# A change to a kernel

A Trainium2 kernel in raw Bass for eight cores. Each change is traced through the code before it is run; then its result is given, and at the end why.

## The inputs

From the reference program:

~~~python
kernel_name = 'mk_hybrid_d1_jaxref_1024_1efda0'
~~~

The reference program's inputs, by name, type and shape, before any split over the cores:

~~~text
L0_attn_a_z: float32 [8, 2048, 1024]
L0_attn_a_wq: float32 [1024, 64]
L0_attn_a_wk: float32 [1024, 64]
L0_attn_a_wv: float32 [1024, 64]
L0_attn_a_fcq_w: float32 [64, 1024]
L0_attn_a_fcq_b: float32 [1024]
L0_attn_a_fck_w: float32 [64, 1024]
L0_attn_a_fck_b: float32 [1024]
L0_attn_a_fcv_w: float32 [64, 1024]
L0_attn_a_fcv_b: float32 [1024]
L0_attn_a_fco_w: float32 [1024, 1024]
L0_attn_a_fco_b: float32 [1024]
L0_attn_b_w_qkv: float32 [1024, 3072]
L0_attn_b_w_proj: float32 [1024, 1024]
L0_attn_b_b_proj: float32 [1024]
L0_ffn_w1: float32 [1024, 4096]
L0_ffn_b1: float32 [4096]
L0_ffn_w2: float32 [4096, 1024]
L0_ffn_b2: float32 [1024]
~~~

## The kernel

This version passes the check below. Parts that the changes do not touch are left out, as marked.

~~~python
import numpy as np
from contextlib import ExitStack
import concourse.bass as bass
import concourse.mybir as mybir
F32 = mybir.dt.float32
BF16 = mybir.dt.bfloat16
AF = mybir.ActivationFunctionType
ALU = mybir.AluOpType
AX = mybir.AxisListType
T = 2048
D = 1024
QW = 512
NT = 4
KC = 16
NPAIR = 8
EPS = 1e-5
DOWN_A, DOWN_B = 52, 42
NSLOT = 6
VW = 192
def prologue():
    for c in range(8):
        yield "prep", 1, 0, c
    yield "stat", 1, 0
    for t in range(NT):
        for c in range(3):
            yield "apply", 1, t, c
        if t + 1 < NT:
            for c in range(8):
                yield "prep", 1, t + 1, c
        for c in range(3, 8):
            yield "apply", 1, t, c
        if t + 1 < NT:
            yield "stat", 1, t + 1
        yield "zqk", t
        yield "zv", t
        yield "ka", 0, t
        if t:
            yield "kan", 0, t - 1
    yield "kan", 0, NT - 1
    yield "qa", 0, 0
    yield "qan", 0, 0
def ka_units(c):
    for t in range(NT):
        yield "ka", c, t
        if t:
            yield "kan", c, t - 1
    yield "kan", c, NT - 1
    yield "qa", 0, c
    yield "qan", 0, c
def kb_units(t, lo=0, hi=8):
    for c in range(lo, hi):
        yield "kb", t, c
        if c >= 3:
            yield "kbn", t, c - 3
    if hi == 8:
        for c in range(5, 8):
            yield "kbn", t, c
def qb_units(t):
    for c in range(8):
        yield "qb", t, c, 0
        yield "qb", t, c, 1
        if c >= 2:
            yield "qbn", t, c - 2
    yield "qbn", t, 6
    yield "qbn", t, 7
    if t:
        yield "ebb", t
def down_units(u, lo, hi):
    for i in range(lo, hi):
        yield "down", u, i // 8, i % 8
        if u < NT and i % 8 == 7:
            yield "prep", 3, u, i // 8
def spread(slots, lo, hi, units):
    units = list(units)
    n = len(units)
    for i, un in enumerate(units):
        slots[lo + i * (hi - lo) // n].append(un)
def next_q(slots, u):
    if u < 3:
        for c in range(7):
            slots[8 * c + 10].append(("qa", u + 1, c))
            slots[8 * c + 12].append(("qan", u + 1, c))
    if u and u <= 3:
        slots[2].insert(0, ("qa", u, 7))
        slots[3].insert(0, ("qan", u, 7))
def fill_first():
    s = [[] for _ in range(64)]
    for c in range(1, 8):
        spread(s, 8 * c - 8, 8 * c - 2, ka_units(c))
    spread(s, 1, 60, (("fvo", c, h) for c in range(8) for h in range(2)))
    s[61].append(("abias",))
    next_q(s, 0)
    return s
COST = {"proj": 8, "up": 8, "kb": 8, "vb": 8, "down": 4, "qb": 4, "stat": 16}
def level(slots, parts):
    todo = [(lo, un) for lo, units in parts for un in units]
    cost = [COST.get(un[0], 0) for lo, un in todo]
    i = 0
    for g in range(64):
        share = sum(cost[i:]) / (64 - g)
        done = 0
        while i < len(todo) and todo[i][0] <= g and (
                g == 63 or done + cost[i] / 2 <= share or not cost[i]):
            slots[g].append(todo[i][1])
            done += cost[i]
            i += 1
def proj_units(u, old=None):
    for e in range(8):
        if old is not None:
            yield "apply", 3, old, e
        yield "proj", u, e
        yield "prep", 2, u, e
def applies_with(u, units):
    units = list(units)
    for c in range(8):
        yield from units[c * len(units) // 8:(c + 1) * len(units) // 8]
        yield "apply", 2, u, c
def fill_a(v):
    u = v - 1
    s = [[] for _ in range(64)]
    parts = []
    if u:
        parts.append((0, down_units(u - 1, DOWN_A, 64)))
        parts.append((0, [("stat", 3, u - 1)]))
        parts.append((3, proj_units(u, u - 1)))
        parts.append((6, [("stat", 2, u)]))
        parts.append((6, applies_with(u, kb_units(u - 1))))
        parts.append((6, (("vb", u - 1, i) for i in range(8))))
    else:
        parts.append((3, proj_units(u)))
        parts.append((10, [("stat", 2, u)]))
        parts.append((12, (("apply", 2, u, c) for c in range(8))))
    parts.append((15, (("up", u, i) for i in range(32))))
    if u == 1:
        parts.append((15, qb_units(0)))
    parts.append((15, down_units(u, 0, DOWN_A)))
    level(s, parts)
    next_q(s, v)
    return s
def between():
    yield from down_units(2, DOWN_A, 64)
    yield "stat", 3, 2
    yield from proj_units(3, 2)
    yield from kb_units(2, 0, 4)
    yield "stat", 2, 3
    yield from applies_with(3, kb_units(2, 4, 8))
    for i in range(4):
        yield "vb", 2, i
    for i in range(32):
        yield "up", 3, i
    yield from down_units(3, 0, 64)
    yield "vb", 2, 4
    yield "vb", 2, 5
    yield "stat", 3, 3
    yield "vb", 2, 6
    yield "vb", 2, 7
    for c in range(8):
        yield "apply", 3, 3, c
    yield from kb_units(3)
    for i in range(8):
        yield "vb", 3, i
    yield "bstart",
def fill_b(v):
    u = v - 1
    s = [[] for _ in range(64)]
    if u < 4:
        spread(s, 0, 21, qb_units(1))
        spread(s, 21, 42, qb_units(2))
        spread(s, 42, 62, qb_units(3))
        return s
    parts = []
    carry = list(down_units(u - 1, DOWN_B, 64)) if u > 4 else []
    parts.append((0, carry[:8]))
    parts.append((3 if u > 4 else 2, proj_units(u)))
    parts.append((8, [("stat", 2, u)]))
    parts.append((8, applies_with(u, carry[8:])))
    parts.append((13, (("up", u, i) for i in range(32))))
    parts.append((13, down_units(u, 0, DOWN_B)))
    level(s, parts)
    return s
def tail():
    u = 7
    yield "rcp", 63, 0
    yield "rcp", 63, 1
    yield "nrm", 63
    yield from down_units(6, DOWN_B, 50)
    yield from proj_units(u)
    yield from down_units(6, 50, 56)
    yield "stat", 2, u
    yield from applies_with(u, down_units(6, 56, 64))
    for i in range(32):
        yield "up", u, i
    yield from down_units(u, 0, 64)
def order_of_work():
    yield from prologue()
    for u in range(8):
        slots = fill_first() if u == 0 else fill_a(u) if u < 4 else fill_b(u)
        for g in range(64):
            yield "att", u, g // 8, g % 8
            p = 8 * u + g // 8 - 1
            if p >= 0 and p != 31 and g % 8 < 2:
                yield "rcp", p, g % 8
            first = u > 0 and u != 4 and g // 8 == 1
            if p >= 0 and p != 31 and g % 8 == 2 and not first:
                yield "nrm", p
            yield from slots[g]
            if first and g % 8 == 5:
                yield "nrm", p
        if u == 3:
            yield "rcp", 31, 0
            yield "rcp", 31, 1
            yield "nrm", 31
            yield from between()
    yield from tail()
NORMS = ("kan", "qan", "kbn", "qbn")
def build():
    nc = bass.Bass("TRN2", target_bir_lowering=False)
    xt_d = nc.dram_tensor("xt", [NT, 128, 4096], F32, kind="ExternalInput").ap()
    wqk_d = nc.dram_tensor("wqk", [128, 1024], F32, kind="ExternalInput").ap()
    wv_d = nc.dram_tensor("wv", [128, 512], F32, kind="ExternalInput").ap()
    fcqk_d = nc.dram_tensor("fcqk", [128, 1024], F32, kind="ExternalInput").ap()
    fcvt_d = nc.dram_tensor("fcvt", [128, 512], F32, kind="ExternalInput").ap()
    fco_d = nc.dram_tensor("fco", [4, 128, 2048], F32, kind="ExternalInput").ap()
    wproj_d = nc.dram_tensor("wproj", [4, 128, 2048], F32, kind="ExternalInput").ap()
    wqkv_d = nc.dram_tensor("wqkv", [12, 128, 2048], F32, kind="ExternalInput").ap()
    w1_d = nc.dram_tensor("w1", [16, 128, 2048], F32, kind="ExternalInput").ap()
    w2_d = nc.dram_tensor("w2", [16, 128, 2048], F32, kind="ExternalInput").ap()
    bias_d = nc.dram_tensor("biascols", [128, 80], F32, kind="ExternalInput").ap()
    yT = nc.dram_tensor("yT", [D, T], F32, kind="ExternalOutput").ap()
    wqkv_b = nc.dram_tensor("wqkv_b", [12, 128, 2048], BF16, kind="Internal").ap()
    w1_b = nc.dram_tensor("w1_b", [16, 128, 2048], BF16, kind="Internal").ap()
    w2_b = nc.dram_tensor("w2_b", [16, 128, 2048], BF16, kind="Internal").ap()
    ka_h = nc.dram_tensor("ka_h", [8, 128, T], BF16, kind="Internal").ap()
    kb_h = nc.dram_tensor("kb_h", [8, 128, T], BF16, kind="Internal").ap()
    vb_h = nc.dram_tensor("vb_h", [8, 128, KC * VW], BF16, kind="Internal").ap()
    qb_h = nc.dram_tensor("qb_h", [4, 8, 128, QW], BF16, kind="Internal").ap()
    xs_h = nc.dram_tensor("xs_h", [4, 128, 4096], F32, kind="Internal").ap()
    xn_h = nc.dram_tensor("xn_h", [128, 4096], BF16, kind="Internal").ap()
    work = list(order_of_work())
    with ExitStack() as ctx:
        def sbt(nm, shp, dt):
            return ctx.enter_context(nc.sbuf_tensor(nm, shp, dt))
        def pst(nm, shp, dt):
            return ctx.enter_context(nc.psum_tensor(nm, shp, dt))
        def sem(nm):
            return ctx.enter_context(nc.semaphore(nm))
        XR = sbt("XR", [128, 2 * 4096], F32)
        HF = sbt("HID", [128, 8192], F32)
        WR = sbt("WR", [128, NSLOT * 2048], BF16)
        PRJ = sbt("PRJ", [128, 8192], BF16)
        XN = sbt("XN", [128, 4096], BF16)
        XN3 = sbt("XN3", [128, 4096], BF16)
        XSQ = sbt("XSQ", [128, 4096], BF16)
        OT = sbt("OT", [128, 4096], BF16)
        PB = sbt("PB", [128, 4 * 1024], BF16)
        QT = sbt("QT", [128, 4096], BF16)
        ST = sbt("ST", [128, 4096], BF16)
        KB = sbt("KB", [128, 3 * 2048], BF16)
        VR = sbt("VR", [128, 2 * KC * VW], BF16)
        MEAN = sbt("MEAN", [128, 512], F32)
        RSTD = sbt("RSTD", [128, 512], F32)
        TMP = sbt("TMP", [128, 1024], F32)
        ZC = sbt("ZC", [128, 512], F32)
        OC = sbt("OC", [128, 1024], F32)
        NSQ = sbt("NSQ", [128, 3072], BF16)
# ... lines 266 to 269 left out
        RCOL = sbt("RCOL", [128, 4], F32)
        epsb = sbt("epsb", [128, 1], F32)
        BV = sbt("BV", [128, 16], BF16)
        BVF = sbt("BVF", [128, 8], F32)
        ABIAS = sbt("ABIAS", [128, 8], F32)
        KM = sbt("KM", [128, 32], F32)
        KX = sbt("KX", [128, 8], F32)
        KMB = sbt("KMB", [128, 32], F32)
        KXB = sbt("KXB", [128, 8], F32)
        QXA = sbt("QXA", [128, 32], F32)
        QX = sbt("QX", [128, 32], F32)
        EB = sbt("EB", [128, 16], F32)
        EBB = sbt("EBB", [128, 32], F32)
        S0 = pst("S0", [128, 1024], F32)
        S1 = pst("S1", [128, 1024], F32)
        SB = (S0, S1)
        PO = pst("PO", [128, 1024], F32)
        F0 = pst("F0", [128, 512], F32)
        F1 = pst("F1", [128, 512], F32)
        FB = (F0, F1)
        QK64 = VR[:, 0:2048]
        FCQK = VR[:, 2048:3072]
        VL = VR[:, KC * VW:2 * KC * VW]
        WQK = XN3[:, 0:1024]
        WV = XN3[:, 1024:1536]
        FCV = XN3[:, 2048:3072]
        HID = HF[:, :].bitcast(BF16)
        def scale1(t):
            return (RSTD if t % 2 == 0 else MEAN)[:, :]
        def mean1(t):
            return SB[t % 2][:, 0:512]
        def square1(t):
            return PO[:, 0:512]
        def b_col(base, c):
            return bcols[:, base + c:base + c + 1]
        def xtile(u):
            if u in (-2, -1):
                return HF[:, (u + 2) * 4096:(u + 2) * 4096 + 4096]
            return XR[:, (u % 2) * 4096:(u % 2) * 4096 + 4096]
        def xch(ln, c):
            k, u = ln
            v = u - 4 if k == 1 and u >= 2 else u
            return xtile(v)[:, c * 512:c * 512 + 512]
        def xnch(ln, c):
            k, u = ln
            if k == 1:
                base = XN if u % 2 == 0 else OT
            else:
                base = XN if k == 2 or u == 3 else XN3
            return base[:, c * 512:c * 512 + 512]
        def chunk(buf, c, n=512):
            return buf[:, c * n:c * n + n]
        def kbuf(p):
            return KB[:, (p % 3) * 2048:(p % 3) * 2048 + 2048]
        def vbuf(p):
            return VR[:, (p % 2) * KC * VW:(p % 2 + 1) * KC * VW]
        def v_parts(buf):
            return buf.rearrange("p (k x d) -> p k x d", x=3, d=64)
        def otile(u, c):
            return OT[:, c * 512:c * 512 + 512]
        bank_of, turn_of = {}, {}
        turns = [0, 0]
        open_bank, last_bank = None, 1
        def take(key, b):
            bank_of[key], turn_of[key] = b, turns[b]
            turns[b] += 1
        for un in work:
            kind = un[0]
            if kind in ("att", "prep", "apply", "bstart", "rcp", "nrm", "ebb"):
                continue
            if un[:2] == ("stat", 1):
                continue
            if kind == "stat":
                for j in range(2):
                    b = 1 - open_bank if open_bank is not None else 1 - last_bank
                    take(un + (j,), b)
                    last_bank = b
                continue
            if kind in ("down", "qb"):
                key = un[:3]
                if un[3] == 0:
# ... lines 351 to 361 left out
        norm_no, norm_list = {}, {"a": [], "b": []}
        for un in work:
# ... lines 364 to 367 left out
        st_no, st_before, st_last = {}, {}, {}
        for un in work:
# ... lines 370 to 375 left out
        for un in work:
# ... lines 377 to 384 left out
        for un in work:
# ... lines 386 to 401 left out
        def block(name):
            o = (block_no[name] % NSLOT) * 2048
            return WR[:, o:o + 2048]
# ... lines 405 to 421 left out
        s_pv = sem("pv_done")
        s_oz = sem("oz_copied")
        s_zs = sem("sums_shifted")
        s_vo = sem("ones_in_dram")
# ... lines 426 to 438 left out
        s_nsq = [sem("norm_sq%d" % i) for i in range(6)]
# ... lines 440 to 448 left out
        s_st = [sem("st_spilled%d" % c) for c in range(8)]
        s_sv = [sem("v_spilled_half%d" % c) for c in range(8)]
        def nslot(kind, i):
            return 2 + i % 4 if kind[1] == "b" else i % 2
        def nturn(kind, i):
            return i // (4 if kind[1] == "b" else 2) + 1
        def full(key):
            return s_full[bank_of[key]], turn_of[key] + 1
        def freed(key):
            return s_free[bank_of[key]], turn_of[key] + 1
        def bank(key):
            return FB[bank_of[key]]
        def k_loads(p):
            return p // 3 + 1 - (3, 3, 2)[p % 3]
        def v_loads(p):
            return (p - 32) // 2 + 1
        def pe_take(pe, key):
            if turn_of[key]:
                pe.wait_ge(s_free[bank_of[key]], turn_of[key])
            return FB[bank_of[key]]
        def pe_block(pe, name):
            if name[0] == "fco":
                pe.wait_ge(s_fco, 16 * 4)
            else:
                n = block_no[name]
                pe.wait_ge(s_w[n % NSLOT],
                           16 * (n // NSLOT) + (0 if n % NSLOT < 4 else 16))
            return block(name)
        def pe_scores(pe, s):
            p, kc = s // 16, s % 16
            u, c = p // 8, p % 8
            if kc == 0:
# ... lines 481 to 484 left out
                if u < 4:
                    pe.wait_ge(*freed(("qa", u, c)))
                else:
                    pe.wait_ge(s_ql[c], 16 * (u - 3))
# ... lines 489 to 497 left out
        def pe_values(pe, s):
# ... lines 499 to 510 left out
            pe.matmul(PO[:, 512:1024], v[:, 64:192], pb[:, 512:1024], start=first,
                      stop=last).then_inc(s_pv, 1)
        def pe_program(pe):
            pe.wait_ge(s_const, 6)
            for un in work:
# ... lines 516 to 595 left out
                elif kind in NORMS:
                    i = norm_no[un]
                    ps = pe_take(pe, un)
                    pe.wait_ge(s_nsq[nslot(un[0], i)], nturn(un[0], i))
                    pe.matmul(ps[:, :], ones[:, :], chunk(NSQ, nslot(un[0], i)), start=True,
                              stop=True).then_inc(s_full[bank_of[un]], 1)
# ... lines 602 to 645 left out
                elif kind == "qb":
# ... lines 647 to 659 left out
                    if q == 1:
                        t.then_inc(s_full[bank_of[un[:3]]], 1)
                elif kind == "vb":
                    t0, h, j = un[1], un[2] // 4, un[2] % 4
                    w = (pe_block(pe, ("vb", t0, h, 0)), pe_block(pe, ("vb", t0, h, 1)))
                    ps = pe_take(pe, un)
                    for dc in range(8):
# ... lines 667 to 671 left out
                    t.then_inc(s_full[bank_of[un]], 1)
                elif kind == "up":
                    u, uc = un[1:]
                    w = pe_block(pe, ("up", u, uc // 2))
                    ps = pe_take(pe, un)
                    for dc in range(8):
# ... lines 678 to 682 left out
                    t.then_inc(s_full[bank_of[un]], 1)
                elif kind == "down":
                    u, e, q = un[1:]
                    if q == 0:
                        pe_take(pe, un[:3])
                        if e == 0:
                            pe.wait_ge(*freed(("up", u, 30)))
                            pe.wait_ge(*freed(("up", u, 31)))
                    ps = bank(un[:3])
                    if q % 4 == 0:
                        pe_block(pe, ("down", u, e, q // 4))
                    w = block(("down", u, e, q // 4))
                    for uc in range(4 * q, 4 * q + 4):
                        o = (uc % 16) * 128
# ... lines 697 to 700 left out
        def act_exp(act, s):
# ... lines 702 to 706 left out
            if s >= 4:
                act.wait_ge(s_pv, s - 3)
            act.wait_ge(s_s, s + 1)
            col = (u % 2) * 8 + c if u < 4 else (u - 4) * 8 + c
# ... lines 711 to 713 left out
        def act_program(act):
            act.dma_start(xtile(0)[:, 2048:4096], xt_d[0][:, 2048:4096]).then_inc(s_x[0], 16)
            act.wait_ge(s_const, 6)
            for un in work:
                kind = un[0]
                if kind == "att":
                    s = 2 * (64 * un[1] + 8 * un[2] + un[3])
                    if s in (0, 512):
                        act_exp(act, s)
                        act_exp(act, s + 1)
                    if s + 2 not in (512, 1024):
                        act_exp(act, s + 2)
                        act_exp(act, s + 3)
                    if un[1] == 0 and un[3] == 2:
                        c = un[2]
                        act.wait_ge(*freed(("ka", c, 3)))
                        act.dma_start(ka_h[c], kbuf(c)).then_inc(s_ka[c], 16)
                elif un[:2] == ("prep", 1):
                    t0, c = un[2:]
                    if c == 0:
# ... lines 734 to 736 left out
                    act.activation(chunk(XSQ, c), xch((1, t0), c),
                                   AF.Square).then_inc(s_sq, 1)
                elif kind == "prep":
                    ln, c = un[1:3], un[3]
                    n = ln_no[ln]
                    act.wait_ge(*freed(("proj" if ln[0] == 2 else "down", ln[1], c)))
                    if c == 0 and n == 0:
                        act.wait_ge(s_m1, 8)
                    if c == 0 and n:
                        prev = [k for k, v in ln_no.items() if v == n - 1][0]
                        act.wait_ge(*full(("stat",) + prev + (1,)))
                    if c == 0 and ln == (2, 4):
                        act.wait_ge(*full(("qb", 1, 7)))
                    act.activation(chunk(XSQ, c), xch(ln, c),
                                   AF.Square).then_inc(s_sq, 1)
                elif un[:2] == ("stat", 1):
                    t0 = un[2]
                    act.wait_ge(s_m1, 2 * t0 + 1)
# ... lines 755 to 757 left out
                    act.activation(scale1(t0), mean1(t0), AF.Square).then_inc(s_v1, 1)
                elif un[:2] == ("apply", 1) and un[3] == 2:
                    t0 = un[2]
                    act.wait_ge(s_v1, 2 * t0 + 2)
# ... lines 762 to 764 left out
                    act.activation(scale1(t0), scale1(t0), AF.Exp,
                                   scale=-0.5).then_inc(s_l1, 1)
                elif kind == "stat":
                    n = ln_no[un[1:]]
                    act.wait_ge(*freed(un + (1,)))
# ... lines 770 to 780 left out
                                   AF.Identity).then_inc(s_rk, 1)
                    act.wait_ge(s_rk, 5 * t0 + 1)
                    for j in range(4):
                        t = act.activation(v_parts(VL)[:, 4 * t0 + j, 0, :],
                                           bank(un)[:, 64 * j:64 * j + 64], AF.Identity,
                                           scale=RCOL[:, j:j + 1])
                        t.then_inc(s_rk if j < 3 else s_free[bank_of[un]], 1)
                    act.wait_ge(s_rk, 5 * t0 + 4)
                    act.wait_ge(*freed(un))
                    k = slice(4 * t0, 4 * t0 + 4)
                    act.activation(v_parts(VL)[:, k, 2, :], v_parts(VL)[:, k, 0, :],
                                   AF.Identity).then_inc(s_rk, 1)
                elif kind == "kb" or kind == "qb" and un[3] == 1:
                    t0, c = un[1:3]
                    i = norm_no[kind + "n", t0, c]
                    act.wait_ge(*freed(un[:3]))
                    if i >= 4:
                        act.wait_ge(*full(norm_list["b"][i - 4]))
                    act.activation(chunk(NSQ, nslot(un[0], i)), chunk(ST, c),
                                   AF.Square).then_inc(
                        s_nsq[nslot(un[0], i)], 1)
                elif kind == "vb":
                    t0, i = un[1:]
                    act.wait_ge(*full(un))
                    act.wait_ge(s_st[i], 16 * st_no[un])
                    act.activation(chunk(ST, i), bank(un)[:, :],
                                   AF.Identity).then_inc(s_free[bank_of[un]], 1)
                elif kind == "up":
                    u, uc = un[1:]
                    act.wait_ge(*full(un))
                    if uc == 0 and u:
                        act.wait_ge(*full(("down", u - 1, 7)))
                    act.activation(chunk(HID, uc), bank(un)[:, :], AF.Gelu,
                                   bias=b_col(48, uc)).then_inc(s_free[bank_of[un]], 1)
        def dve_resid(dve, key, u, e, bias):
            dve.wait_ge(*full(key))
            x = xtile(u)[:, e * 512:e * 512 + 512]
            dve.scalar_tensor_tensor(x, bank(key)[:, :], bias, x, ALU.add,
                                     ALU.add).then_inc(s_free[bank_of[key]], 1)
        def dve_program(dve):
            dve.memset(ones[:, :], 1.0).then_inc(s_const, 1)
# ... lines 822 to 838 left out
            for un in work:
                kind = un[0]
                if kind == "att":
                    u, c, d = un[1:]
                    p = 8 * u + c
                    if d < 7:
                        continue
                    dve.wait_ge(s_pv, 16 * p + 16)
                    if p:
                        dve.wait_ge(s_ot, 2 * p)
# ... lines 849 to 859 left out
                elif kind == "nrm":
# ... lines 861 to 863 left out
                    if c == 0 and u:
                        dve.wait_ge(*full(("proj", u - 1, 7)))
                    if p == 0:
                        dve.wait_ge(*full(("zv", 3)))
# ... lines 868 to 870 left out
                    dve.tensor_mul(o[64:128, :], OC[64:128, 512:1024],
                                   ZC[64:128, :]).then_inc(s_ot, 1)
                elif kind == "prep":
                    ln, c = un[1:3], un[3]
                    if ln[0] == 1:
# ... lines 876 to 879 left out
                    else:
                        dve.wait_ge(*freed(("proj" if ln[0] == 2 else "down", ln[1], c)))
                        if c == 0 and (ln[0] == 2 and ln[1] or ln == (3, 3)):
                            v = ln[1] - 1 if ln[0] == 2 else 3
                            dve.wait_ge(*full(("up", v, 31)))
                        if c == 0 and ln == (2, 4):
                            dve.wait_ge(*full(("qb", 3, 7)))
                        if c == 0 and ln == (2, 0):
                            dve.wait_ge(*full(("zv", 2)))
                        if c == 0 and ln == (3, 0):
                            dve.wait_ge(*full(("zv", 3)))
                        if c == 0 and ln == (3, 1):
                            dve.wait_ge(*full(("qb", 0, 7)))
                        if c == 0 and ln == (3, 2):
                            dve.wait_ge(*full(("vb", 1, 7)))
                            dve.wait_ge(s_xn[0], 16)
                    dve.tensor_copy(xnch(ln, c), xch(ln, c)).then_inc(s_xb, 1)
                elif un[:2] == ("stat", 1):
                    continue
                elif un[:2] == ("apply", 1):
                    t0, c = un[2:]
                    if c == 0:
# ... lines 902 to 908 left out
                elif kind == "zqk":
                    dve.wait_ge(*full(un))
                    dve.wait_ge(s_l1, 2 * un[1] + 2)
                    dve.tensor_mul(chunk(QK64, un[1]), bank(un)[:, :],
                                   scale1(un[1])).then_inc(s_free[bank_of[un]], 1)
                elif kind == "stat":
                    n = ln_no[un[1:]]
                    if n == 0:
# ... lines 917 to 929 left out
                    dve.scalar_tensor_tensor(RSTD[:, :], bank(k1)[:, :], 1.0 / D,
                                             RSTD[:, :], ALU.mult,
                                             ALU.subtract).then_inc(
                                                 s_free[bank_of[k1]], 1)
                elif kind == "apply":
                    ln, c = un[1:3], un[3]
                    n = ln_no[ln]
                    if c == 0:
                        dve.wait_ge(s_lx, 2 * n + 2)
                    tmp = chunk(TMP, c % 2)
                    if c >= 2 or n:
                        dve.wait_ge(s_ap, 16 * n + 2 * c - 2)
                    dve.tensor_sub(tmp, xch(ln, c), MEAN[:, :]).then_inc(s_ap, 1)
                    dve.wait_ge(s_ap, 16 * n + 2 * c + 1)
                    dve.tensor_mul(xnch(ln, c), tmp, RSTD[:, :]).then_inc(s_ap, 1)
                elif kind == "ka":
# ... lines 946 to 953 left out
                    dve.wait_ge(*freed(un))
                    i = norm_no["kan", c, t0]
                    if i >= 2:
                        dve.wait_ge(*full(norm_list[un[0][1]][i - 2]))
                    dve.tensor_mul(chunk(NSQ, nslot(un[0], i)), kt, kt).then_inc(
                        s_nsq[nslot(un[0], i)], 1)
                elif kind == "qa":
                    u, c = un[1:]
                    dve.wait_ge(*full(un))
# ... lines 963 to 967 left out
                    dve.wait_ge(*freed(un))
                    i = norm_no["qan", u, c]
                    if i >= 2:
                        dve.wait_ge(*full(norm_list[un[0][1]][i - 2]))
                    dve.tensor_mul(chunk(NSQ, nslot(un[0], i)), qt, qt).then_inc(
                        s_nsq[nslot(un[0], i)], 1)
                elif kind in ("kan", "kbn"):
                    c, t0 = un[1:] if kind == "kan" else un[:0:-1]
                    dve.wait_ge(*full(un))
                    km = (KM if kind == "kan" else KMB)[:, 4 * c + t0:4 * c + t0 + 1]
                    dve.reduce_max(km, bank(un)[:, :], axis=AX.X).then_inc(s_free[bank_of[un]], 1)
                    if kind == "kan" and t0 == 3:
                        dve.wait_ge(*freed(un))
                        dve.wait_ge(*freed(("kan", c, 2)))
                        dve.reduce_max(KX[:, c:c + 1], KM[:, 4 * c:4 * c + 4],
                                       axis=AX.X).then_inc(s_kx, 1)
                elif kind in ("qan", "qbn"):
                    t0, c = un[1:]
                    col = 8 * t0 + c
# ... lines 987 to 1003 left out
                elif kind == "abias":
# ... lines 1005 to 1009 left out
                    dve.tensor_add(ABIAS[:, :], ABIAS[:, :],
                                   bcols[:, 24:32]).then_inc(s_bv, 1)
                elif kind == "proj":
                    u, e = un[1:]
                    if e == 0:
# ... lines 1015 to 1020 left out
                    dve_resid(dve, un, u, e,
                              ABIAS[:, e:e + 1] if u < 4 else b_col(32, e))
                elif kind == "down":
                    u, e, q = un[1:]
                    if q == 7:
                        if e == 0:
                            dve.wait_ge(s_ap, 16 * ln_no[2, u] + 16)
                        dve_resid(dve, un[:3], u, e, b_col(40, e))
                elif kind == "kb" or kind == "qb" and un[3] == 1:
                    key, c = un[:3], un[2]
                    dve.wait_ge(*full(key))
                    if st_no[key]:
                        dve.wait_ge(s_st[c], 16 * st_no[key])
                        old = st_before[key]
                        if old[0] == "vb":
                            dve.wait_ge(s_sv[c], 16 * (old[1] + 1))
                        else:
                            i = norm_no[old[0] + "n", old[1], c]
                            dve.wait_ge(s_nsq[nslot("kb", i)], nturn("kb", i))
                    dve.tensor_copy(chunk(ST, c), bank(key)[:, :]).then_inc(
                        s_free[bank_of[key]], 1)
                elif kind == "ebb":
                    t0 = un[1]
                    o = slice(8 * t0, 8 * t0 + 8)
                    dve.wait_ge(*freed(("qbn", t0, 6)))
                    dve.wait_ge(*freed(("qbn", t0, 7)))
                    dve.scalar_tensor_tensor(EBB[:, o], QX[:, o], -1.0 / 16.0,
                                             KXB[:, :], ALU.mult,
                                             ALU.add).then_inc(s_ebb, 1)
                elif kind == "bstart":
                    dve.wait_ge(*freed(("kbn", 3, 6)))
                    dve.wait_ge(*freed(("kbn", 3, 7)))
                    dve.reduce_max(KXB[:, :], KMB[:, :].rearrange(
                        "p (c t) -> p c t", t=4), axis=AX.X).then_inc(s_kx, 1)
# ... lines 1055 to 1061 left out
        def sp_program(sp):
            sp.dma_start(bcols[:, :], bias_d).then_inc(s_bias, 16)
            sp.dma_start(xtile(0)[:, 0:2048], xt_d[0][:, 0:2048]).then_inc(s_x[0], 16)
            for t in range(1, NT):
                sp.wait_ge(s_x[t - 1], 32)
                for h in range(2):
                    o = slice(2048 * h, 2048 * h + 2048)
                    sp.dma_start(xtile(t if t < 2 else t - 4)[:, o],
                                 xt_d[t][:, o]).then_inc(s_x[t], 16)
            copied = {"up": 0, "down": 0, "kb": 0}
            for n, name in enumerate(blocks):
                kind = name[0]
                if kind == "fco":
                    continue
                if kind == "up":
                    src = w1_b[name[2]]
                    if name[1] == 0 and name[2] == 0:
                        sp.wait_ge(s_c1, 16 * 16)
                elif kind == "down":
                    src = w2_b[2 * name[2] + name[3]]
                    if name[1] == 0 and name[2] % 2 == 0 and name[3] == 0:
                        sp.wait_ge(s_c2[name[2] // 2], 16 * 4)
                else:
                    if kind == "kb" and name[1:] == (0, 0):
                        sp.wait_ge(s_cq, 16 * 12)
                    src = wqkv_b[{"kb": 0, "vb": 4, "qb": 8}[kind]
                                 + (2 * name[2] + name[3] if kind == "vb" else name[2])]
                if n >= NSLOT:
                    sp.wait_ge(*full(last_user[n - NSLOT]))
# ... lines 1091 to 1093 left out
        def gp_program(gp):
# ... lines 1095 to 1104 left out
            for un in work:
                kind = un[0]
                if un == ("zv", 2):
                    gp.wait_ge(s_x[3], 32)
                    for i in range(4):
                        gp.dma_start(WR[:, i * 2048:i * 2048 + 2048],
                                     fco_d[i]).then_inc(s_fco, 16)
                if un[:2] == ("prep", 1) and un[2]:
                    t0, c = un[2:]
                    if c == 0:
# ... lines 1115 to 1118 left out
                if kind == "att":
                    u, c, d = un[1:]
                    p = 8 * u + c
                    gp_copy(gp, 64 * u + 8 * c + d)
                    if d == 0 and (8 <= p + 2 < 32 or p + 2 >= 34) and p + 2 < 64:
                        gp_load_k(gp, p + 2)
                    if d == 1 and p >= 32 and p + 1 < 64:
                        gp.wait_ge(s_pv, 16 * p)
                        gp_load_v(gp, p + 1)
                    if d == 1 and 24 <= p - 1 < 56 and p != 32:
                        gp_load_q(gp, p - 1)
                elif kind == "kb":
                    t0, c = un[1:]
                    gp.wait_ge(*freed(un))
                    gp.dma_start(kb_h[c][:, t0 * 512:t0 * 512 + 512],
                                 chunk(ST, c)).then_inc(s_st[c], 16)
                elif kind == "qb" and un[3] == 1:
                    t0, c = un[1:3]
                    gp.wait_ge(*freed(un[:3]))
                    gp.dma_start(qb_h[t0, c], chunk(ST, c)).then_inc(s_st[c], 16)
                elif kind == "vb":
                    t0, h, j = un[1], un[2] // 4, un[2] % 4
                    gp.wait_ge(*freed(un))
                    kc = 4 * t0 + j
                    v = vb_h[4 * h:4 * h + 4, :, kc * VW:kc * VW + VW].rearrange(
                        "c p d -> p c d")
                    st = chunk(ST, un[2]).rearrange("p (c d) -> p c d", c=4)
                    gp.dma_start(v[:, :, 0:64], st[:, :, 0:64]).then_inc(s_sv[un[2]], 16)
                    gp.dma_start(v[:, :, 128:192],
                                 st[:, :, 64:128]).then_inc(s_st[un[2]], 16)
                elif kind == "apply" and un[1] == 3 and un[3] == 7:
                    t0 = un[2]
                    gp.wait_ge(s_ap, 16 * ln_no[3, t0] + 16)
                    if t0 == 1:
                        gp.dma_start(xn_h, XN3[:, :]).then_inc(s_xn[0], 16)
                    gp.dma_start(xs_h[t0], xtile(t0)).then_inc(s_xs[t0 % 2], 16)
                    gp.wait_ge(s_xs[t0 % 2], 16 * (t0 // 2) + 16)
                    if t0 < 2:
                        gp.dma_start(xtile(t0), xt_d[t0 + 2]).then_inc(s_xl[t0], 16)
                    else:
                        gp.dma_start(xtile(t0), xs_h[t0 - 2]).then_inc(s_xl[t0 - 2], 16)
                elif kind == "proj" and un[1:] == (3, 7):
                    gp.wait_ge(*full(un))
                    for i in range(4):
                        gp.dma_start(PRJ[:, i * 2048:i * 2048 + 2048],
                                     wproj_d[i]).then_inc(s_prj, 16)
                elif kind == "bstart":
                    for c in range(8):
                        gp.wait_ge(s_st[c], 16 * (st_no["vb", 3, c] + 1))
                        gp.wait_ge(s_sv[c], 16 * 4)
                    gp_load_k(gp, 32)
                    gp.wait_ge(s_vo, 16 * 8)
                    gp.wait_ge(s_pv, 512)
                    gp_load_v(gp, 32)
                    gp_load_q(gp, 31)
                    gp_load_k(gp, 33)
                    gp.wait_ge(s_xn[0], 16)
                    gp.wait_ge(*full(("stat", 3, 3, 1)))
                    gp.dma_start(XSQ[:, :], xn_h).then_inc(s_xn[1], 16)
                elif kind == "down" and un[1] >= 4 and un[3] == 7:
                    u, e = un[1:3]
                    gp.wait_ge(*freed(un[:3]))
                    gp.dma_start(yT[e * 128:e * 128 + 128, (u - 4) * QW:(u - 3) * QW],
                                 xtile(u)[:, e * 512:e * 512 + 512]
                                 ).then_inc(s_y[u % 2], 16)
                    if e == 7 and u < 6:
                        gp.wait_ge(s_y[u % 2], 16 * 8)
                        gp.dma_start(xtile(u), xs_h[u - 2]).then_inc(s_xl[u % 2], 16)
        def gp_copy(gp, g):
# ... lines 1188 to 1198 left out
                gp.dma_start(wqkv_b[i], wqkv_d[i]).then_inc(s_cq, 16)
            elif 120 <= g < 128:
                c = g - 120
                gp.wait_ge(s_e, 2 * g)
                gp.dma_start(v_parts(vb_h[c])[:, :, 1, :],
                             v_parts(VL)[:, :, 1, :]).then_inc(s_vo, 16)
        def gp_load_k(gp, p):
            gp.wait_ge(s_s, 16 * (p - 3) + 16)
            if p < 32:
                gp.wait_ge(s_ka[p % 8], 16)
            if p - 3 < 8:
                gp.wait_ge(s_ka[p - 3], 16)
            gp.dma_start(kbuf(p), (ka_h if p < 32 else kb_h)[p % 8]).then_inc(
                s_kl[p % 3], 16)
        def gp_load_v(gp, p):
            gp.dma_start(vbuf(p), vb_h[p % 8]).then_inc(s_vl[p % 2], 16)
        def gp_load_q(gp, p):
            gp.wait_ge(s_s, 16 * p + 16)
            t0 = p // 8 + 1 - 4
            gp.wait_ge(s_st[p % 8], 16 * (st_no["qb", t0, p % 8] + 1))
            gp.dma_start(chunk(QT, p % 8), qb_h[t0, p % 8]).then_inc(s_ql[p % 8], 16)
        sp_program(nc.sync)
        gp_program(nc.gpsimd)
        pe_program(nc.tensor)
        act_program(nc.scalar)
        dve_program(nc.vector)
    return nc
def _pack_col_tiles(a):
    w = a.shape[1]
    return np.ascontiguousarray(
        a.reshape(8, 128, w).transpose(1, 0, 2).reshape(128, 8 * w))
def host_prep(inp):
# ... lines 1231 to 1247 left out
    def pair_rows(w):
        return np.ascontiguousarray(
            w.reshape(4, 2, 128, 1024).transpose(0, 2, 1, 3).reshape(4, 128, 2048))
# ... lines 1251 to 1271 left out
    for c in range(z.shape[0]):
        m = dict(shared)
        m["xt"] = np.ascontiguousarray(z[c].reshape(NT, QW, 8, 128).transpose(
            0, 3, 2, 1).reshape(NT, 128, 4096))
        in_maps.append(m)
    return in_maps
from concourse.bass_utils import run_bass_kernel_spmd
def kernel(**inputs):
    in_maps = host_prep(inputs)
    nc = build()
    res = run_bass_kernel_spmd(nc, in_maps, core_ids=list(range(8)))
    out = np.stack([np.asarray(res.results[c]["yT"]).T for c in range(8)])
    return np.ascontiguousarray(out.astype(np.float32))
~~~

## The check

Each version is built for the chip and then run in the instruction-level simulator with its race detector on. The run must end, and the outputs must be finite and agree with the reference within bounds. A version can fail by a data race, a semaphore race, a deadlock, NaN or inf, wrong values, a read of memory that it has not written, or a refusal by the build. The simulator fills memory that was never written with NaN and refuses most reads of bytes that still belong to an earlier tile.

## Change 1, to the kernel above

~~~diff
--- before.py
+++ after.py
@@ -14,7 +14,7 @@
 KC = 16
 NPAIR = 8
 EPS = 1e-5
-DOWN_A, DOWN_B = 52, 42
+DOWN_A, DOWN_B = 48, 40
 NSLOT = 6
 VW = 192
 def prologue():
@@ -91,7 +91,7 @@
     s[61].append(("abias",))
     next_q(s, 0)
     return s
-COST = {"proj": 8, "up": 8, "kb": 8, "vb": 8, "down": 4, "qb": 4, "stat": 16}
+COST = {"proj": 8, "kb": 8, "vb": 8, "down": 4, "qb": 4, "stat": 16}
 def level(slots, parts):
     todo = [(lo, un) for lo, units in parts for un in units]
     cost = [COST.get(un[0], 0) for lo, un in todo]
@@ -156,17 +156,19 @@
     yield "vb", 2, 7
     for c in range(8):
         yield "apply", 3, 3, c
-    yield from kb_units(3)
-    for i in range(8):
+    yield from kb_units(3, 0, 4)
+    for i in range(4):
         yield "vb", 3, i
+    yield from kb_units(3, 4, 8)
     yield "bstart",
 def fill_b(v):
     u = v - 1
     s = [[] for _ in range(64)]
     if u < 4:
-        spread(s, 0, 21, qb_units(1))
-        spread(s, 21, 42, qb_units(2))
-        spread(s, 42, 62, qb_units(3))
+        spread(s, 0, 4, (("vb", 3, i) for i in range(4, 8)))
+        spread(s, 4, 23, qb_units(1))
+        spread(s, 23, 43, qb_units(2))
+        spread(s, 43, 62, qb_units(3))
         return s
     parts = []
     carry = list(down_units(u - 1, DOWN_B, 64)) if u > 4 else []
@@ -183,9 +185,9 @@
     yield "rcp", 63, 0
     yield "rcp", 63, 1
     yield "nrm", 63
-    yield from down_units(6, DOWN_B, 50)
+    yield from down_units(6, DOWN_B, 48)
     yield from proj_units(u)
-    yield from down_units(6, 50, 56)
+    yield from down_units(6, 48, 56)
     yield "stat", 2, u
     yield from applies_with(u, down_units(6, 56, 64))
     for i in range(32):
@@ -790,7 +792,7 @@
                     k = slice(4 * t0, 4 * t0 + 4)
                     act.activation(v_parts(VL)[:, k, 2, :], v_parts(VL)[:, k, 0, :],
                                    AF.Identity).then_inc(s_rk, 1)
-                elif kind == "kb" or kind == "qb" and un[3] == 1:
+                elif kind == "kb" and un[1] >= 2:
                     t0, c = un[1:3]
                     i = norm_no[kind + "n", t0, c]
                     act.wait_ge(*freed(un[:3]))
@@ -1039,6 +1041,13 @@
                             dve.wait_ge(s_nsq[nslot("kb", i)], nturn("kb", i))
                     dve.tensor_copy(chunk(ST, c), bank(key)[:, :]).then_inc(
                         s_free[bank_of[key]], 1)
+                    if kind == "qb" or un[1] < 2:
+                        i = norm_no[kind + "n", un[1], c]
+                        dve.wait_ge(*freed(key))
+                        if i >= 4:
+                            dve.wait_ge(*full(norm_list["b"][i - 4]))
+                        dve.tensor_mul(chunk(NSQ, nslot("kb", i)), chunk(ST, c),
+                                       chunk(ST, c)).then_inc(s_nsq[nslot("kb", i)], 1)
                 elif kind == "ebb":
                     t0 = un[1]
                     o = slice(8 * t0, 8 * t0 + 8)
@@ -1132,6 +1141,13 @@
                     gp.wait_ge(*freed(un))
                     gp.dma_start(kb_h[c][:, t0 * 512:t0 * 512 + 512],
                                  chunk(ST, c)).then_inc(s_st[c], 16)
+                    if t0 == 3 and c == 0:
+                        gp_load_q(gp, 31)
+                    if t0 == 3 and c in (3, 4):
+                        gp_load_k(gp, 29 + c)
+                    if t0 == 3 and c == 7:
+                        gp.wait_ge(*full(("qa", 3, 7)))
+                        gp_load_v(gp, 32)
                 elif kind == "qb" and un[3] == 1:
                     t0, c = un[1:3]
                     gp.wait_ge(*freed(un[:3]))
@@ -1163,15 +1179,6 @@
                         gp.dma_start(PRJ[:, i * 2048:i * 2048 + 2048],
                                      wproj_d[i]).then_inc(s_prj, 16)
                 elif kind == "bstart":
-                    for c in range(8):
-                        gp.wait_ge(s_st[c], 16 * (st_no["vb", 3, c] + 1))
-                        gp.wait_ge(s_sv[c], 16 * 4)
-                    gp_load_k(gp, 32)
-                    gp.wait_ge(s_vo, 16 * 8)
-                    gp.wait_ge(s_pv, 512)
-                    gp_load_v(gp, 32)
-                    gp_load_q(gp, 31)
-                    gp_load_k(gp, 33)
                     gp.wait_ge(s_xn[0], 16)
                     gp.wait_ge(*full(("stat", 3, 3, 1)))
                     gp.dma_start(XSQ[:, :], xn_h).then_inc(s_xn[1], 16)
@@ -1208,9 +1215,16 @@
                 gp.wait_ge(s_ka[p % 8], 16)
             if p - 3 < 8:
                 gp.wait_ge(s_ka[p - 3], 16)
+            if 32 <= p < 40:
+                gp.wait_ge(s_st[p % 8], 16 * (st_no["kb", 3, p % 8] + 1))
             gp.dma_start(kbuf(p), (ka_h if p < 32 else kb_h)[p % 8]).then_inc(
                 s_kl[p % 3], 16)
         def gp_load_v(gp, p):
+            if p in (32, 36):
+                gp.wait_ge(s_vo, 16 * 8)
+                for i in range(p - 32, p - 28):
+                    gp.wait_ge(s_st[i], 16 * (st_no["vb", 3, i] + 1))
+                    gp.wait_ge(s_sv[i], 16 * 4)
             gp.dma_start(vbuf(p), vb_h[p % 8]).then_inc(s_vl[p % 2], 16)
         def gp_load_q(gp, p):
             gp.wait_ge(s_s, 16 * p + 16)
~~~

### Trace

1. The diff, in order.
 - `DOWN_A, DOWN_B` go from 52, 42 to 48, 40; `tail` follows (48 for 50). This touches F0/F1 bank turns and weight blocks.
 - `COST` loses `"up": 8`. This touches where `level` places units in `fill_a` and `fill_b`.
 - `between`: `kb 3` is split in two around `vb 3, 0..3`. `fill_b(4)` starts with `vb 3, 4..7`, then the qb spreads move.
 - ACT squares only `kb` with `un[1] >= 2`. DVE gets `tensor_mul` into NSQ slots 2..5 for `qb` and `kb` 0, 1, with `s_nsq`.
 - gp: the K, V and Q loads of pairs 31 to 33 move from `bstart` to `kb 3` units. `gp_load_k` and `gp_load_v` gain waits on `s_st`, `s_sv`, `s_vo`.

2. DOWN constants. 48 and 40 are multiples of 8, so no `down` group is left open across a boundary. With 52, the completed groups before the cut were e = 0..5 (i = 7..47), which is the same set as with 48. The remainders are `down_units(u - 1, 48, 64)` and, for B, `carry` of 24 units split 8 and 16. In `tail` the ranges 40..48, 48..56, 56..64 cover everything once. This closes.

3. `COST` without `up`. `cost = [COST.get(un[0], 0) ...]` now gives up zero, so 256 leaves every sum. `share = sum(cost[i:]) / (64 - g)` therefore shrinks, and the units ahead of up are placed later. Question: does anything sit at a fixed slot and depend on those units? In `order_of_work`, `first` is `u > 0 and u != 4 and g // 8 == 1`, and then `if first and g % 8 == 5: yield "nrm", p` puts the norm of pair 8u at the end of g = 13. In DVE, that `nrm` has `if c == 0 and u: dve.wait_ge(*full(("proj", u - 1, 7)))`. So `proj u-1, 7` has a deadline. The slots must be counted.

4. First trip, `fill_a(1)`, u = 0. Costs: 8 proj = 64, stat 16, 48 down = 192; total 272. The projs have lo 3.
 - g = 3: share 272/61 = 4.46; 0 + 4 fits, then 8 + 4 does not. One proj.
 - g = 4: 264/60 = 4.40, one. The shares then run 4.34, 4.28, 4.21, 4.14, 4.07.
 - g = 10: 216/54 = 4.00, and 4 <= 4 holds, so proj 7 lands here.
 Slot 10 precedes slot 13, so `nrm 8` finds `proj 0, 7` earlier in the work. The stat of cost 16 needs a share of 8, so it waits until g = 38 (208/26 = 8); that only delays work. This trip closes.

5. Middle trip, `fill_a(2)`, u = 1. Costs: carry of 16 down = 64, `stat 3, 0` 16, 8 proj 64, `stat 2, 1` 16, 8 kb 64, 8 vb 64, up 0, 16 qb 64, 48 down 192; total 544.
 - g = 0: share 8.5. Downs fit at 0 + 2 and 4 + 2; 8 + 2 = 10 does not. Two per slot.
 - g = 7: 488/57 = 8.56, the last two downs; the stat would need 8 + 8.
 - g = 8: 480/56 = 8.57, `stat 3, 0` fits at 0 + 8; done = 16; the free `apply` follows; proj needs 20 and stays.
 - g = 9: 464/55 = 8.44, proj 0 fits at 4; the next needs 8 + 4 = 12 and does not. One proj per slot.
 - g = 13: 432/51 = 8.47, proj 4. Then proj 5, 6, 7 at g = 14, 15, 16.

6. The same trip before the change, as a check on the count: 12 carry downs 48, 16, 64, 16, 64, 64, up 256, qb 64, 52 downs 208; total 800, share 12.5. Three downs per slot fill g = 0..3, the stat g = 4 (752/60 = 12.53), and at g = 5 the share 736/59 = 12.47 admits 4 and 12, two projs per slot. Proj 7 is at g = 8, well before 13. The deadline was met before and is missed now.

7. Can PE still reach `proj 1, 7` while DVE is held? DVE at the end of g = 13 of u = 2 executes `nrm 16` (pair 16: u = 2, c = 0) and waits for full of `("proj", 1, 7)`. In DVE's order, the residuals of proj 5, 6, 7 come after this. A proj bank is freed only by `dve_resid(...).then_inc(s_free[...])` on DVE. PE has two banks, F0 and F1. It may take them for proj 5 and proj 6, but for proj 7 `pe_take` issues `pe.wait_ge(s_free[bank_of[key]], turn_of[key])`, and whichever bank it has was last taken by proj 5 or 6 or something after. Neither has been freed, since DVE is stopped. The omitted bank assignment cannot help: three units in two banks need one release. No other engine frees a proj bank. PE waits for DVE and DVE for PE, for ever.

8. Is the omitted text able to break the cycle? Lines 861 to 863 of `nrm` define u and c; `if c == 0 and u` with `p == 0` beside it leaves only the pair's own unit and chunk, and pair 16 is the first of unit 2. No queue is reordered in a way that helps: the Trainium skill's page on PSUM states the ScalarE and VectorE queues are strict FIFO and that matmuls start and complete in program order. The finding stands mostly on printed lines; PE's own `proj` branch is among those left out.

9. DVE squares. Does `vb 0, i` on ACT overwrite ST while DVE still squares it? ACT waits `full(un)`; PE issues all `kbn 0` before `vb 0`, and each waits `s_nsq`, so the read is over. The slot's reuse waits `full(norm_list["b"][i - 4])`, which orders ACT and DVE increments of one `s_nsq`. `tensor_mul` has SBUF operands in bf16 with both inputs at partition 0, which is legal, and `dve.wait_ge(*freed(key))` makes the copy visible first.

10. kb 3 split. ACT squares `kb 3` itself, and `vb 3, i` follows on ACT; `s_st` covers the spill. `kb_units(3, 4, 8)` still emits kbn 1..7 once each. Order is kept.

11. Moved loads. The removed waits were `s_st` and `s_sv` for vb 3 (now in `gp_load_v` at p = 32 and 36, four each), `s_vo` (kept there) and `s_pv >= 512` (replaced by `full(("qa", 3, 7))`, a different event whose sufficiency depends partly on omitted PE lines). K loads wait on the `kb 3` spill of their own chunk. All of this comes after unit 3 and is reached later than step 7.

12. Weighing. The unit-2 cycle follows from the slot arithmetic alone, on every schedule, and occurs before the moved loads or the kb 3 split run. The forecast is a hang at `nrm 16`, with DVE waiting for `proj 1, 7` and PE waiting for a bank that only DVE can free.

Verdict before the run: it deadlocks (chance of passing: 4 in 100).

### Result

The version deadlocked.

~~~text
DeadlockException: Deadlock detected!
simulate(): machine quiescent with 5 timeline(s) still parked — deadlock:
  Core 0: PE waits for ACT, ACT waits for DVE, DVE waits for PE.
  Core 0: PE is stuck at I-4858 (EventSemaphore, just before kernel.py:496): exp_done (Sem132) is 288 and must be >= 289. ACT I-16811 (Activation, kernel.py:713) would add 1, but comes 5 instructions after I-16806, where ACT is stuck; 735 more instructions would add to it.
  Core 0: ACT is stuck at I-16806 (EventSemaphore, just before kernel.py:752): bank1_read (Sem130) is 97 and must be >= 98. DVE I-20872 (TensorScalarPtr, kernel.py:820) would add 1, but comes 4 instructions after I-20868, where DVE is stuck; 262 more instructions would add to it.
  Core 0: DVE is stuck at I-20868 (EventSemaphore, just before kernel.py:871): bank1_full (Sem128) is 98 and must be >= 99. PE I-4879 (Matmult, kernel.py:634) would add 1, but comes 21 instructions after I-4858, where PE is stuck; 261 more instructions would add to it.
  Core 0: SP is stuck at I-134 (EventSemaphore, just before kernel.py:1100): bank0_full (Sem127) is 100 and must be >= 103. PE I-4908 (Matmult, kernel.py:551) would add 1, but comes 50 instructions after I-4858, where PE is stuck; 260 more instructions would add to it.
  Core 0: PL is stuck at I-852 (EventSemaphore, just before kernel.py:1170): ln_apply (Sem149) is 28 and must be >= 32. DVE I-20876 (TensorTensor, kernel.py:944) would add 1, but comes 8 instructions after I-20868, where DVE is stuck; 163 more instructions would add to it.
~~~

## Trying a fix

Steps 3, 5 and 7 found it: DVE's wait for bank1_full 99 is `nrm 16`, likely for proj 1, 7. ACT needs bank1_read 98, and PE, needing exp_done 289, stops earlier. Unpriced `up` is the cause. Every `level` trip must place its projs by g = 13.

~~~diff
--- before.py
+++ after.py
@@ -96,4 +96,5 @@
     todo = [(lo, un) for lo, units in parts for un in units]
     cost = [COST.get(un[0], 0) for lo, un in todo]
+    last = max(j for j, (lo, un) in enumerate(todo) if un[0] == "proj")
     i = 0
     for g in range(64):
@@ -101,5 +102,6 @@
         done = 0
         while i < len(todo) and todo[i][0] <= g and (
-                g == 63 or done + cost[i] / 2 <= share or not cost[i]):
+                g == 63 or g >= 12 and i <= last or
+                done + cost[i] / 2 <= share or not cost[i]):
             slots[g].append(todo[i][1])
             done += cost[i]
~~~

At g = 12 everything up to the last proj is placed, before the norm at g = 13. This also covers units 2, 4, 5 and 6, where proj 7 would come late; unit 0 keeps its slots. Pricing `up` again would still leave unit 2's proj 7 at g = 14. Order inside the list is unchanged. The risk is what the hang hid: the later trips, the moved loads and the DVE squares with their left-out neighbours. The printed waits seem to cover them. Chance of passing: 80 in 100.

The patched version failed with a data race.

~~~text
RaceCondition: Single-core race (core 0)
WRITE(ST) without proper synchronization with prior op READ(ST) which is Activation instruction #831, but this WRITE is only synchronized with Activation instructions through #830.
Prior Instruction I-17903 : ACT Activation out=[dt.bfloat16@NSQ_set+1536:[[3072, 128], [1, 512]]] in=[dt.bfloat16@ST_set+512:[[4096, 128], [1, 512]], 0, 1, 0] func=ActivationFunctionType.Square  update:S[norm_sq3]++1
Current Instruction I-17915 : ACT Activation out=[dt.bfloat16@ST_set+512:[[4096, 128], [1, 512]]] in=[dt.float32@F1_set:[[512, 128], [1, 512]], 0, 1, 0] func=ActivationFunctionType.Identity  update:S[bank1_read]++1
~~~

### A second try, on top of the first

The deadlock is gone; the race it hid now shows. I-17903 squares ST chunk 1 into NSQ slot 3 (norm_sq3); I-17915 writes that chunk from F1, with ACT known complete only through #830, not #831. `kb_units(3, 0, 4)` yields only `kbn 3, 0`, so `vb 3, 1` to `vb 3, 3` now precede their `kbn` units. Earlier every `kbn` came first, and PE's `s_nsq` wait reached ACT through `full(un)`. Here `full(un)` and `s_st[i]` cover the matmuls and the spill, not the square. The split line set it off, and step 10 missed it. The repair must order each square before its chunk's vb write. A wait on that square's own `s_nsq` turn does so and keeps the split; it covers chunks 1 to 3 alike.

~~~diff
--- before.py
+++ after.py
@@ -808,4 +808,6 @@
                     act.wait_ge(*full(un))
                     act.wait_ge(s_st[i], 16 * st_no[un])
+                    n = norm_no["kbn", t0, i]
+                    act.wait_ge(s_nsq[nslot("kb", n)], nturn("kb", n))
                     act.activation(chunk(ST, i), bank(un)[:, :],
                                    AF.Identity).then_inc(s_free[bank_of[un]], 1)
~~~

The square of chunk i for the same t0 always comes earlier in the work and depends on no vb, so the wait can be met. Later increments of that slot follow `full` of the norm that read it, so they are ordered after the counted one and cannot race. What remains is the stretch after this point: the loads moved ahead of `bstart`, `vb 3, 4` to `vb 3, 7` beside attention, and the later trips of `fill_b`. Chance of passing: 80 in 100.

The patched version passed the check.

The pass confirms that the two patches together end the deadlock and the race; the patched version was not run on a chip. They cure both faults and keep unpriced `up`, the 48 and 40 cuts and the split. Late projs bunch in slot 12. Outside `vb 3, 1` to `vb 3, 3` the new wait is redundant. The second forecast's "depends on no vb" is too wide: DVE's kb copy can wait for an earlier vb's spill (`s_sv[c]`).

## Why change 1 failed

Two rules decide the case.

A unit that a fixed slot waits for needs a deadline of its own, unless something else, such as the weights, brings it in early enough. `level` had no deadline: the price of `up`, for unit 2 together with the cut at 52, brought the projs in early enough. Before the change it put `proj 1, 7` at slot 8, while `nrm 16` stands at the end of slot 13. Each engine stops at its wait in program order, which comes from the code and the message. The waits form the cycle on a chip too (PE's wait for the exponential is in lines left out and known from the message), so a chip would hang.

Under the check, a chunk of ST may be overwritten only after a wait or an explicit drain that covers its last reader, even when reader and writer are both on ACT. The race detector's message shows that queue order alone was not counted; the run does not show whether a chip would let this write overtake that read. Before the split every `kbn` of a token tile came ahead of its first vb, so the chain through PE stood in for that wait.

The trace in hindsight. The forecast was right about the deadlock. Step 5 decided it; its slots and shares recount.

Step 12 is false in "PE waiting for a bank that only DVE can free": PE waits for `exp_done` >= 289, and the cycle runs through ACT's prep. Step 7's `pe_take` cycle for proj 7 would hold as well, but PE is parked before it.

Missed: in unit 4's trip, `level` puts `proj 4, 7` in slot 18, also after slot 13 (not run without the patch).

Step 10's "Order is kept" is false. It named no wait between ACT's square of `kb 3, 1..3` and its overwrite of ST, and the first try's run reported that race on chunk 1. Step 9's chain through `kbn` holds for `vb 0`, but not for `vb 3, 1..3` after the split. Step 11 leaned partly on omitted lines; the patched version passed with those moved loads unchanged.

To carry over. When a cost table or weight that places work in slots changes, recompute the slot of each unit that a fixed-slot consumer waits for, and follow every in-order queue, the activation engine's included, between the two. When a sequence of units is split, look for a buffer whose reuse was ordered only by the units that used to stand in between.
